# A change to a kernel

A Trainium2 kernel in raw Bass. Each change is traced through the code before it is run; then its result is given, and at the end why.

## The inputs

The reference program's inputs, by name, type and shape:

~~~text
x: float32 [3125, 256]
src: int32 [53125]
dst: int32 [53125]
edge_attr_10: float32 [53125, 10]
edge_attr_4: float32 [53125, 4]
L0_gnn_Wq: float32 [256, 256]
L0_gnn_bq: float32 [256]
L0_gnn_Wk: float32 [256, 256]
L0_gnn_bk: float32 [256]
L0_gnn_Wv: float32 [256, 256]
L0_gnn_bv: float32 [256]
L0_gnn_Ws: float32 [256, 256]
L0_gnn_bs: float32 [256]
L0_mix_Wqkv: float32 [1536, 256]
L0_mix_Wout: float32 [256, 512]
L0_mix_bout: float32 [256]
L0_ffn_gate_w: float32 [256, 8]
L0_ffn_gate_b: float32 [8]
L0_ffn_w1: float32 [8, 256, 1024]
L0_ffn_b1: float32 [8, 1024]
L0_ffn_w2: float32 [8, 1024, 256]
L0_ffn_b2: float32 [8, 256]
L1_gnn_w_00_0: float32 [64, 64]
L1_gnn_w_11_0: float32 [64, 64]
L1_gnn_w_01_1: float32 [64, 64]
L1_gnn_w_10_1: float32 [64, 64]
L1_gnn_fc_w1: float32 [10, 64]
L1_gnn_fc_w2: float32 [64, 1]
L1_mix_Wq: float32 [256, 256]
L1_mix_bq: float32 [256]
L1_mix_Wk: float32 [256, 256]
L1_mix_bk: float32 [256]
L1_mix_Wv: float32 [256, 256]
L1_mix_bv: float32 [256]
L1_mix_Wfc: float32 [256, 256]
L1_mix_bfc: float32 [256]
L1_ffn_W_gat: float32 [256, 16]
L1_ffn_att_src: float32 [4, 4]
L1_ffn_att_dst: float32 [4, 4]
L1_ffn_b_gat: float32 [16]
L1_ffn_ln_gamma: float32 [16]
L1_ffn_ln_beta: float32 [16]
L1_ffn_W1: float32 [4, 256, 512]
L1_ffn_b1: float32 [4, 512]
L1_ffn_W2: float32 [4, 512, 256]
L1_ffn_b2: float32 [4, 256]
L1_ffn_edge_index: int32 [2, 32768]
~~~

## The kernel

This version passes the check below. Parts that the changes do not touch are left out, as marked.

~~~python
import itertools
from contextlib import ExitStack
import concourse.bass as bass
from concourse import mybir
from concourse.bass import ds
F32 = mybir.dt.float32
I32 = mybir.dt.int32
BF = mybir.dt.bfloat16
ALU = mybir.AluOpType
ACT = mybir.ActivationFunctionType
AX = mybir.AxisListType
P = 128
N = 3125
D = 256
NB = (N + P - 1) // P
# ... lines 16 to 21 left out
NONODE = NPAD
E1 = 53125
C1 = (E1 + P - 1) // P
U = 8
T1 = C1 + NB - 1
G1 = (T1 + P - 1) // P
H1 = 8
EG = 32768
CG = EG // P
C2 = (CG + NB + U - 1) // U * U
# ... lines 32 to 44 left out
MH = 16
DH = 64
# ... lines 47 to 74 left out
def wide(ap, shape):
    return ap.to_broadcast(shape)
def make_constants(nc, k):
    with Scope(nc) as s:
        made = s.sem("constants_made")
        with nc.Block(no_gpsimd_drain=True) as block:
            @block.gpsimd
            def _(pool):
# ... lines 83 to 92 left out
                nc.gpsimd.iota(k.head_i[:, :], [[-1, H1]], base=H1, channel_multiplier=1).then_inc(made, 1)
# ... lines 94 to 97 left out
                nc.gpsimd.affine_select(out=k.step_mask[:, :], in_=k.step_mask[:, :], compare_op=ALU.is_gt, fill=0.0,
                                        base=1, pattern=[[-H1, 2 * U]], channel_multiplier=1).then_inc(made, 1)
                nc.gpsimd.affine_select(out=k.head_row[:, :], in_=k.head_row[:, :], compare_op=ALU.not_equal, fill=1.0,
                                        base=0, pattern=[[0, 2 * U], [-1, H1]], channel_multiplier=1).then_inc(made, 1)
                pool.wait_ge(made, 12)
                nc.gpsimd.affine_select(out=k.step_mask[:, :], in_=k.step_mask[:, :], compare_op=ALU.is_gt, fill=0.0,
                                        base=H1, pattern=[[H1, 2 * U]], channel_multiplier=-1).then_inc(made, 1)
# ... lines 105 to 112 left out
            def _(dve):
                v = nc.vector
                dve.wait_ge(made, 16)
                v.tensor_scalar(k.head_i[:, :], k.head_i[:, :], H1 - 1, None, ALU.bitwise_and).then_inc(made, 1)
# ... lines 117 to 123 left out
class Steps:
    def __init__(self, nc, s, k, name, pairs, chunks, groups, e):
        self.nc, self.k, self.pairs, self.chunks, self.groups, self.e = nc, k, pairs, chunks, groups, e
        row = s.sb(name + "last_i", [1, max(chunks, groups * P)], I32)
# ... lines 128 to 273 left out
def segment_softmax(nc, k, name, groups, heads, score, valid, starts, ends, scale, x1, xnT):
    J = groups * heads // 4
    with Scope(nc) as s:
# ... lines 277 to 292 left out
        with nc.Block(no_gpsimd_drain=True) as block:
# ... lines 294 to 326 left out
            def _(act):
# ... lines 328 to 330 left out
                nc.scalar.activation(x[:, :, :, :], x[:, :, :, :], ACT.Exp, scale=scale).then_inc(gone, 1)
# ... lines 332 to 500 left out
def normed_block(nc, k, act, b, slot, sem):
    nc.scalar.activation(slot, k.X[:, ds(b, 1), :].rearrange("p b d -> p (b d)"), ACT.Identity,
                         bias=k.shift[:, ds(b, 1)], scale=k.rstd[:, ds(b, 1)]).then_inc(sem, 1)
AT_COUNT, AT_CUTS, AT_MARK = 1, 5, 11
def project0(nc, k, pj, q_parts, kv_tab, pairs, e):
    PER = 5
    LASTT = NB // B5 - 1
    with Scope(nc) as s:
# ... lines 509 to 512 left out
        kv = s.sb("p0_kv", [P, B5, MH, DH])
# ... lines 514 to 533 left out
        with nc.Block(no_gpsimd_drain=True) as block:
            @block.scalar
            def _(act):
# ... lines 537 to 540 left out
                def turn(i, last=False):
                    for j in range(B5):
# ... lines 543 to 547 left out
                        nc.scalar.activation(kv[:, j, 0:K8, :], ps_m[:, 0:K8, :], ACT.Copy).then_inc(k_kept, 1)
# ... lines 549 to 590 left out
            def _(pe):
# ... lines 592 to 597 left out
                def product(j):
                    for q in range(4):
                        ins = nc.tensor.matmul(dots[:, q, :], kv[:, j, 8 + 2 * q:10 + 2 * q, :].rearrange("p h d -> p (h d)"),
                                               kv[:, j, 2 * q:2 * q + 2, :].rearrange("p h d -> p (h d)"),
# ... lines 602 to 644 left out
            def _(dve):
                v = nc.vector
                v.memset(zero[:, :], 0.0).then_inc(zeroed, 1)
                v.memset(kv[:, B5 - 1], 0.0).then_inc(zeroed, 1)
# ... lines 649 to 664 left out
                def turn(i, first=False, last=False):
                    c = Chain(dve, chain, i * (PER * B5))
                    for j in range(B5):
                        b = i * B5 + j
                        if not first:
# ... lines 670 to 683 left out
                        c.link(v.tensor_tensor(kv[:, j, K8:MH, :], ps_m[:, K8:MH, :], wide(st[:, 2, 0:K8].unsqueeze(2), [P, K8, DH]), ALU.mult))
# ... lines 685 to 705 left out
                turn(0, first=True)
# ... lines 707 to 744 left out
def blocks_of(nc, engine, e, i):
    def loaded(row):
        return nc.values_load_multi_w_load_instructions(
            row, engines=(engine,), min_val=0, max_val=NB - 1,
# ... lines 749 to 753 left out
Q4 = U // 2
B16 = 2 * U
RING = 8
AHEAD = 12
def attention(nc, k, e, q_parts, kv_tab, acc):
    HD = D // H1
    W = D + H1
    SCALE = float(HD ** -0.5)
    halves, duos = T1 // Q4, T1 // 2
    batches = -(-T1 // B16)
    NHOT, NEDGE, NROW = 4, 3, 4
    with Scope(nc) as s:
        kv = s.sb("at_kv", [P, RING * Q4, 2 * D + H1])
        rel_row = s.sb("at_rel_row", [P, NROW, Q4 * P], BF)
        away_n = s.sb("at_away_n", [P, Q4 * P], BF)
        away_e = s.sb("at_away_e", [P, Q4, P])
        hot_n = s.sb("at_hot_n", [P, NHOT, Q4 * P], BF)
        hot_e = s.sb("at_hot_e", [P, NEDGE, Q4, P])
        nothing = s.sb("at_nothing", [P, W], BF)
        first_hot = s.sb("at_first_hot", [P, 2])
        score = s.sb("at_score", [P, 2, B16, H1])
        below = s.sb("at_below", [P, B16, H1])
        flags = s.sb("at_flags", [P, 2, 2, P])
        link = s.sb("at_link", [H1, 2, 2, B16])
        runs = s.sb("at_runs", [P, 2, P])
        corner = s.sb("at_corner", [P, 2, B16])
        ends = s.sb("at_ends", [H1, 2, 36])
        pick = s.sb("at_pick", [P, 2, B16])
        enter = s.sb("at_enter", [P, 2])
        fall = s.sb("at_fall", [H1, 2])
        fade = s.sb("at_fade", [H1, 2])
        fade_diag = s.sb("at_fade_diag", [H1, H1])
        shrink = s.sb("at_shrink", [P, H1])
# ... lines 787 to 790 left out
        corners, entering, fading = ps_t[0:H1, 256:256 + 2 * B16], ps_t[:, 320:356], ps_t[:, 384:384 + H1]
        fwd, bwd = runs[:, 0, :], runs[:, 1, :]
        got = [s.sem(f"at_got{h}") for h in range(RING)]
        rowed = [s.sem(f"at_rowed{h}") for h in range(NROW // 2)]
        flagged = [s.sem(f"at_flagged{h}") for h in range(2)]
        (cleared, away, hotted, built, firsted, asked, multiplied, reduced, scored, turned, chain, cornered, crossed, linked, spread, maxed,
         fell, faded, squared, spanned, rescaled, returned, diffed, exped, weighted, summed, added) = (
            s.sem("at_" + q) for q in (
                "cleared", "away", "hotted", "built", "firsted", "asked", "multiplied", "reduced", "scored", "turned", "chain", "cornered",
                "crossed", "linked", "spread", "maxed", "fell", "faded", "squared", "spanned", "rescaled", "returned", "diffed", "exped",
                "weighted", "summed", "added"))
        weighed = s.sem("at_weighed")
        def slot(hh):
            return slice(hh % RING * Q4, hh % RING * Q4 + Q4)
        def halves_of(j):
            return list(range(4 * j, min(4 * j + 4, halves))) if 0 <= j < batches else []
# ... lines 807 to 823 stand in the diff
                        pool.wait_ge(multiplied, (t - AHEAD) // 2)
# ... lines 825 to 832 stand in the diff
                    if 2 * d >= halves:
                        return
                    if d >= NROW // 2:
                        sp.wait_ge(hotted, 2 * d - NROW + 2)
                    h = d % (NROW // 2)
                    sp.dma_start(rel_row[:, 2 * h:2 * h + 2, :].rearrange("p h n -> p (h n)"),
                                 wide(e.rel_rows[d * U:(d + 1) * U, :].rearrange("t e -> (t e)").rearrange("(a n) -> a n", a=1),
                                      [P, U * P])).then_inc(rowed[h], 16)
                for d in range(2):
                    rows(d)
                for j in range(batches):
                    rows(2 * j + 2)
                    if j >= 2:
                        sp.wait_ge(maxed, j - 1)
                    sp.dma_start(flags[:, j % 2].rearrange("p x e -> p (x e)"),
                                 wide(e.flags_tab[j * B16:(j + 1) * B16].rearrange("t x e -> t (x e)").unsqueeze(1),
                                      [B16, H1, 2 * P])).then_inc(flagged[j % 2], 16)
                    sp.dma_start(link[:, j % 2], wide(e.link_tab[:, j * B16:(j + 1) * B16].unsqueeze(0), [H1, 2, B16]),
                                 allow_slow_non_contiguous=True).then_inc(flagged[j % 2], 16)
                    rows(2 * j + 3)
            @block.scalar
            def _(act):
                a = nc.scalar.activation
                made = [0]
                def node_hot(hh):
                    if hh >= halves:
                        return
                    act.wait_ge(rowed[hh // 2 % (NROW // 2)], 16 * (hh // NROW + 1))
                    if hh:
                        act.wait_ge(hotted, hh)
                    if hh >= NHOT:
                        act.wait_ge(asked, 2 * (hh - NHOT) + 2)
                    a(away_n[:, :], rel_row[:, hh % NROW, :], ACT.Abs, bias=k.neg_col[:, :]).then_inc(away, 1)
                    made[0] += 1
                    act.wait_ge(away, made[0])
                    a(hot_n[:, hh % NHOT, :], away_n[:, :], ACT.Relu, bias=k.ones[:, 0:1], scale=-1.0).then_inc(hotted, 1)
                def first(j):
                    if j >= batches:
# ... lines 871 to 874 left out
                    a(first_hot[:, j % 2:j % 2 + 1], hot_n[:, 4 * j % NHOT, 0:1], ACT.Copy).then_inc(firsted, 1)
                def edge_hot(hh):
                    if hh >= halves:
                        return
                    if hh:
                        act.wait_ge(built, hh)
                    for u in range(Q4):
                        a(away_e[:, u, :], k.count_row[:, 0:P], ACT.Abs, bias=e.rel[:, hh * Q4 + u:hh * Q4 + u + 1], scale=-1.0).then_inc(away, 1)
                    made[0] += Q4
                    act.wait_ge(away, made[0])
# ... lines 885 to 890 stand in the diff
                for x in range(4, 8):
                    node_hot(x)
                for j in range(batches):
                    if j:
                        act.wait_ge(fell, j)
                        a(fade[:, j % 2:j % 2 + 1], fall[:, j % 2:j % 2 + 1], ACT.Exp, scale=SCALE).then_inc(faded, 1)
                    act.wait_ge(diffed, j + 1)
                    for x, hh in enumerate(halves_of(j)):
                        act.wait_ge(got[hh % RING], 16 * Q4 * (hh // RING + 1))
# ... lines 900 to 906 stand in the diff
                    node_hot(4 * j + 10)
                    edge_hot(4 * j + 4)
                    node_hot(4 * j + 11)
            @block.tensor
            def _(pe):
                where = {}
                def fetch(dd):
                    if dd >= duos:
                        return
                    i = dd // Q4
                    if dd % Q4 == 0:
# ... lines 918 to 923 left out
                    for u in range(2):
                        t = 2 * dd + u
                        b = where[i][Q4 * u + dd % Q4]
                        for n in range(3):
                            ins = nc.tensor.matmul(ps_q[dd % 3][:, u, :], hot_n[:, t // Q4 % NHOT, t % Q4 * P:(t % Q4 + 1) * P],
                                                   q_parts[:, ds(b, 1), n, :].rearrange("p a d -> p (a d)"), start=(n == 0), stop=(n == 2))
                    ins.then_inc(asked, 1)
                def attend(j, *xs):
                    for x in xs:
                        p = j * U + x
                        if j < 0 or p >= duos:
                            continue
                        if p >= 2:
                            pe.wait_ge(added, p - 1)
# ... lines 938 to 944 stand in the diff
                            t = 2 * p + u
                            if u == 0:
                                to = ps_a[p % 2][:, 0, 0:W]
                            else:
                                r = nc.s_assert_within(where[p // Q4][U + p % Q4], 0, 1,
                                                       skip_runtime_bounds_check_because="a step's block is its neighbour's or the next one")
                                to = ps_a[p % 2][:, ds(r, 1), 0:W].rearrange("p a w -> p (a w)")
                            nc.tensor.matmul(to, hot_e[:, t // Q4 % NEDGE, t % Q4, :], kv[:, t % (RING * Q4), D:2 * D + H1],
                                             start=(u == 0), stop=(u == 1), skip_group_check=True).then_inc(summed, 1)
                        if p % Q4 == Q4 - 1:
                            del where[p // Q4]
                for x in range(4):
                    fetch(x)
                for j in range(batches + 1):
# ... lines 959 to 970 left out
                    if j < batches:
# ... lines 972 to 974 left out
                    if j < batches:
# ... lines 976 to 985 left out
                        if j:
                            pe.wait_ge(squared, j)
                            nc.tensor.matmul(fading, k.ones[0:H1, :], fade_diag[:, :], start=True, stop=True).then_inc(spanned, 1)
            @block.vector
            def _(dve):
# ... lines 991 to 993 left out
                def load(i):
                    if 0 <= i < T1 // U:
                        base[i] = nc.values_load_multi_w_load_instructions(
                            e.step_row[0:1, i, 0:Q4], engines=(mybir.EngineType.DVE,), min_val=0, max_val=NB - 1,
                            skip_runtime_bounds_check_because="build_steps clamps every block to 0..NB-1")[1]
                def multiply(dd):
                    if dd >= duos:
                        return
                    hh, o = dd // 2, slot(dd // 2).start + dd % 2 * 2
                    dve.wait_ge(got[hh % RING], 16 * Q4 * (hh // RING + 1))
                    dve.wait_ge(asked, dd + 1)
                    rows = kv[:, o:o + 2, 0:D]
                    v.tensor_tensor(rows, rows, ps_q[dd % 3][:, :, :], ALU.mult).then_inc(multiplied, 1)
                def reduce(S, x):
                    if x >= len(S):
                        return
                    hh = S[x]
                    dve.wait_ge(multiplied, 2 * hh + 2)
                    v.tensor_reduce(score[:, hh // 4 % 2, x * Q4:(x + 1) * Q4, :],
                                    kv[:, slot(hh), 0:D].rearrange("p u (h d) -> p u h d", d=HD), AX.X, ALU.add).then_inc(reduced, 1)
                def weight(A, x):
                    if x >= len(A):
                        return
                    hh = A[x]
                    dve.wait_ge(exped, hh + 1)
                    rows = kv[:, slot(hh), D:2 * D].rearrange("p u (h d) -> p u h d", d=HD)
                    v.tensor_tensor(rows, rows, wide(kv[:, slot(hh), 2 * D:2 * D + H1].unsqueeze(3), [P, Q4, H1, HD]),
                                    ALU.mult).then_inc(weighted, 1)
                def add(j, x):
# ... lines 1023 to 1028 left out
                    to = acc[:, ds(base[p // Q4][p % Q4], 2), :]
                    v.tensor_tensor(to, to, ps_a[p % 2][:, :, 0:W], ALU.add).then_inc(added, 1)
                def rescale(j):
                    if j < 1 or j >= batches:
# ... lines 1033 to 1038 left out
                    wide_row = acc[:, ds(b, 1), 0:D].rearrange("p a (h d) -> p (a h) d", d=HD)
                    row = acc[:, ds(b, 1), D:W].rearrange("p a h -> p (a h)")
                    v.scalar_tensor_tensor(out=row, in0=shrink[:, :], scalar=1.0, in1=row, op0=ALU.add, op1=ALU.mult).then_inc(cleared, 1)
                    v.scalar_tensor_tensor(out=wide_row, in0=wide(shrink[:, :].unsqueeze(2), [P, H1, HD]), scalar=1.0, in1=wide_row,
# ... lines 1043 to 1051 left out
                for j in range(batches + 1):
                    S, A, i, at = halves_of(j), halves_of(j - 1), j - 1, U * j
                    last = j == batches
# ... lines 1055 to 1061 left out
                    if 1 <= i < batches:
# ... lines 1063 to 1078 left out
                    if not last and j:
                        v.tensor_copy(ends[:, h, 0:1], ends[:, 1 - h, B16:B16 + 1]).then_inc(cleared, 1)
                    reduce(S, 3)
                    if not last:
                        dve.wait_ge(reduced, S[-1] + 1)
                        v.tensor_tensor(x, x, wide(e.hole[:, j * B16:(j + 1) * B16].unsqueeze(2), [P, B16, H1]), ALU.add).then_inc(scored, 1)
                    add(i, 6)
                    add(i, 7)
                    if not last:
# ... lines 1088 to 1091 left out
                        v.tensor_tensor(corner[:, :, :], wide(runs.rearrange("p a e -> p (a e)")[:, P - 1:P + 1].unsqueeze(2), [P, 2, B16]),
                                        wide(k.step_mask[:, :].unsqueeze(1), [P, 2, B16]), ALU.mult).then_inc(cornered, 1)
                    if not last:
# ... lines 1095 to 1097 left out
                        v.tensor_tensor_scan(ends[:, h, 1:B16 + 1], link[:, h, 0, :], corners[:, 0:B16], ends[:, h, 0:1], ALU.add, ALU.max)
                        c.link(v.tensor_tensor_scan(ends[:, h, B16 + 1:2 * B16 + 1][:, ::-1], link[:, h, 1, ::-1], corners[:, B16:2 * B16][:, ::-1],
# ... lines 1100 to 1103 left out
                        c.link(v.tensor_tensor(pick[:, :, :], entering.rearrange("p (a t) -> p a t", t=18)[:, :, 0:B16],
                                               wide(k.step_mask[:, :].unsqueeze(1), [P, 2, B16]), ALU.mult))
# ... lines 1106 to 1108 left out
                        if j:
                            v.tensor_scalar(fall[:, h:h + 1], ends[:, h, 0:1], ends[:, h, B16 + 1:B16 + 2], 0.0, ALU.subtract,
# ... lines 1111 to 1113 left out
                        v.tensor_tensor(below[:, :, :], x, by_max.rearrange("p (t h) -> p t h", h=H1), ALU.subtract).then_inc(diffed, 1)
                        if j:
                            dve.wait_ge(faded, j)
                            v.scalar_tensor_tensor(out=fade_diag[:, :], in0=wide(fade[:, h:h + 1], [H1, H1]), scalar=-1.0,
                                                   in1=k.ident[0:H1, 0:H1], op0=ALU.add, op1=ALU.mult).then_inc(squared, 1)
                dve.wait_ge(added, duos)
def combine0(nc, k, acc, stats):
    with Scope(nc) as s:
# ... lines 1122 to 1125 left out
        rd = s.sb("c0_rd", [P, NB, H1])
# ... lines 1127 to 1129 left out
        HD = D // H1
        with nc.Block(no_gpsimd_drain=True) as block:
# ... lines 1132 to 1169 left out
            def _(dve):
# ... lines 1171 to 1175 left out
                c.link(v.tensor_scalar(rd[:, :, :], acc[:, 0:NB, D:D + H1], 1e-30, None, ALU.max))
# ... lines 1177 to 1180 left out
                def turn(i, last=False):
                    c = Chain(dve, chain, i * (3 * B5) + 2)
                    for j in range(B5):
                        b = i * B5 + j
                        xb = k.X[:, ds(b, 1), :].rearrange("p a d -> p (a d)")
                        ab = acc[:, ds(b, 1), 0:D].rearrange("p a (g d) -> p (a g) d", d=HD)
                        if not (last and j == B5 - 1):
                            keep(b + 1, (j + 1) % B5)
                        c.link(v.tensor_tensor(ab, ab, wide(rd[:, ds(b, 1), :].rearrange("p a g -> p (a g)").unsqueeze(2), [P, H1, HD]), ALU.mult))
# ... lines 1190 to 1220 left out
def experts0(nc, k, a, x0, buf, out_buf, pairs, pair, place_i):
    FC = FE // P
    TC = [(q * P, min(P, CAP - q * P)) for q in range((CAP + P - 1) // P)]
    w1, w2, b1, got = x0.w1, x0.w2, x0.b1, x0.got
    with Scope(nc) as s:
        b2 = s.sb("x0_b2", [P, 2, D])
        rows = s.sb("x0_rows", [P, 2, len(TC), D])
# ... lines 1228 to 1236 left out
        scatter = Scatter(s, "x0_sc_", SORT_SCATTER, RETURN_SCATTER)
        NL = 4 + len(TC)
        with nc.Block(no_gpsimd_drain=True) as block:
            @block.sync
            def _(sp):
                for i in range(0, NE // 2):
                    for j in range(2):
                        e = i * 2 + j
                        sp.wait_ge(used, e + 1)
                        for c, (o, n) in enumerate(TC):
                            sp.dma_start(rows[0:n, j, c, :], buf[ds(e * CAP + o, n), :]).then_inc(got[j], 16)
# ... lines 1248 to 1262 left out
            def _(pool):
                scatter.run(nc, k, pool, pairs, pair, place_i, pace=pace)
            @block.tensor
            def _(pe):
                pe.sem_inc(used, 2)
                def turn_rows(i, e, j):
                    pe.wait_ge(got[j], i * (16 * NL) + 16 * NL)
                    pe.wait_ge(kept, e + 1)
                    for c in range(KC):
                        for q, (o, n) in enumerate(TC):
                            ins = nc.tensor.transpose(ps_t[c][:, o:o + n], rows[0:n, j, q, c * P:(c + 1) * P], k.ident[0:n, 0:n])
                    ins.then_inc(turned, 1)
                def expert(i, j, last=False):
# ... lines 1276 to 1286 left out
                    for q, (o, n) in enumerate(TC):
# ... lines 1288 to 1301 left out
            def _(act):
                act.sem_inc(h_kept, 2)
                for i in range(0, NE // 2):
                    for j in range(2):
# ... lines 1306 to 1310 left out
                        for q, (o, n) in enumerate(TC):
# ... lines 1312 to 1315 left out
            def _(dve):
# ... lines 1317 to 1323 left out
                def turn(i, first=False, last=False):
                    for j in range(2):
# ... lines 1326 to 1328 left out
                        if not first:
                            dve.wait_ge(out[j], i * (16 * len(TC)))
                        for q, (o, n) in enumerate(TC):
# ... lines 1332 to 1334 left out
                turn(0, first=True)
# ... lines 1336 to 1338 left out
def return0(nc, k, out_buf, slot_i, factor, ef, angular, stats, pairs, pair, place_i, x0):
    with Scope(nc) as s:
# ... lines 1341 to 1348 left out
        scatter = Scatter(s, "re_sc_", RETURN_SCATTER, GRAM_SCATTER)
        with nc.Block(no_gpsimd_drain=True) as block:
# ... lines 1351 to 1365 left out
            def _(pool):
# ... lines 1367 to 1373 left out
                scatter.run(nc, k, pool, pairs, pair, place_i)
                ef.angles(pool, angular)
            @block.vector
            def _(dve):
# ... lines 1378 to 1383 left out
                for g in range(NB // B5):
                    yg, zg = y[:, g * B5:(g + 1) * B5, :], z[:, g * B5:(g + 1) * B5, :]
                    xg = k.X[:, g * B5:(g + 1) * B5, :]
                    S = [P, B5, D]
# ... lines 1388 to 1400 left out
RETURN_SCATTER = C2 // U - 8
GRAM_SCATTER = RETURN_SCATTER + 2
MIX_SCATTER = GRAM_SCATTER + 4
def sort_and_route(nc, k, edge_index, pairs, pair, place_i, buf, slot_i, factor, ef, x0):
    turns = C2 // U
# ... lines 1406 to 1409 left out
    with Scope(nc) as s:
# ... lines 1411 to 1417 left out
        given = work[:, 0:4 * CG].bitcast(I32).rearrange("p (a c) -> p a c", a=2)
        digit_i = work[:, 0:4 * C2].bitcast(I32).rearrange("p (a c) -> p a c", a=2)
        loop = s.sb("so_loop", [P, 2, NB])
        digit = s.sb("so_digit", [P, 2, C2], BF)
        count_h = s.sb("so_count_h", [P, P], BF)
        later = x0.space
        assert later.shape[1] == C2 // U - 2 * LENT
        def lo(i):
            return early[i // LENT][:, i % LENT] if i < 2 * LENT else later[:, i - 2 * LENT]
        hi = s.sb("so_hi", [P, C2, NH], BF)
        upto = s.sb("so_upto", [P, C2, NH])
# ... lines 1429 to 1438 left out
        scatter = Scatter(s, "so_sc_", 0, SORT_SCATTER)
# ... lines 1440 to 1444 left out
        S = [P, NB, NE]
# ... lines 1446 to 1458 left out
        got, iotas, chain, cleared, high, hot, counted, kept, tabled, summed, based = (
            s.sem("so_" + q) for q in ("got", "iotas", "chain", "cleared", "high", "hot", "counted", "kept", "tabled", "summed", "based"))
        turned, lowered, alike, ordered, begun, rounded, split, found, picked, ended, placed = (
            s.sem("so_" + q) for q in ("turned", "lowered", "alike", "ordered", "begun", "rounded", "split", "found", "picked", "ended",
# ... lines 1463 to 1466 left out
        asked, exped, chosen, ranked, routed, zeroed, emptied, ready = (
            s.sem("r0_" + q) for q in ("asked", "exped", "chosen", "ranked", "routed", "zeroed", "emptied", "ready"))
# ... lines 1469 to 1472 left out
        with nc.Block(no_gpsimd_drain=True) as block:
            @block.sync
            def _(sp):
                sp.dma_start(given[:, 0, :], dst_v).then_inc(got, 16)
                sp.dma_start(given[:, 1, :], src_v).then_inc(got, 16)
                sp.wait_ge(zeroed, 1)
                sp.dma_start(buf[0:SLOTS, :].rearrange("s d -> (s d)").rearrange("(p m r) -> p m r", p=P, r=run),
                             wide(sent_rows[:, 0:2, :].rearrange("p x d -> p (x d)")[:, 0:run].unsqueeze(1),
                                  [P, per_part // run, run])).then_inc(emptied, 16)
# ... lines 1482 to 1488 stand in the diff
                ef.load(sp, 0, ef.AHEAD)
                per = KC * FE * 2 // (U * P)
                for load, first in ((x0.load1, 2 * LENT), (x0.load2, 2 * LENT + 2 * per)):
                    for e in range(2):
                        sp.wait_ge(turned, 2 * (first + (e + 1) * per))
                        load(sp, e)
            @block.gpsimd
            def _(pool):
# ... lines 1497 to 1504 left out
                columns = scatter.turns * U
                def upto_turn(i):
                    return i if i <= NB else NB + (i - NB) * (columns - NB) // (turns - NB)
                for i in range(turns):
# ... lines 1509 to 1514 left out
                    for c in range(upto_turn(i), upto_turn(i + 1)):
                        if c >= 2 * U and c % U == 0:
                            pool.wait_ge(scatter.sent[c // U % 2], 16 * U * (c // U // 2))
                        pool.wait_ge(placed, max(c // U + 1, i))
                        scatter.one(nc, pairs, pair, place_i, c // U, c)
                for h in range(2):
                    pool.wait_ge(scatter.sent[h], 16 * U * (scatter.turns // 2))
# ... lines 1522 to 1524 left out
            def _(pe):
# ... lines 1526 to 1541 left out
                for i in range(turns):
                    pe.wait_ge(high, i // HP + 1)
# ... lines 1544 to 1609 left out
            def _(act):
                for i in range(turns):
# ... lines 1612 to 1615 left out
                    if 1 <= i <= NB:
# ... lines 1617 to 1619 left out
                        nc.scalar.activation(xT[:, (i - 1) % 2], ps_t[(i - 1) % 2][:, 0:KC, :], ACT.Copy).then_inc(kept_x, 1)
                    act.wait_ge(counted, i + 1)
                    nc.scalar.activation(upto[:, i * U:(i + 1) * U, :].rearrange("p u n -> p (u n)"), ps_c[i % 2], ACT.Copy).then_inc(kept, 1)
                act.wait_ge(asked, 1)
                nc.scalar.activation(rt[:, 1], rt[:, 0], ACT.Exp).then_inc(exped, 1)
                def row(b):
                    if b >= NB:
                        return
                    if b >= XR:
                        act.wait_ge(gone[b % XR], 16 * (b // XR))
                    normed_block(nc, k, act, b, sent_rows[:, b % XR, :], ready)
                act.wait_ge(emptied, 16)
                act.wait_ge(ended, 32)
                row(0)
                row(1)
                def lower(i):
                    h = i % 2
                    for q in range(2):
                        act.wait_ge(turned, 2 * i + q + 1)
                        if i >= 2:
                            act.wait_ge(sought, 2 * i - 3 + q)
                        nc.scalar.activation(lo_t[:, h, q * (U // 2):(q + 1) * (U // 2), :], ps_t[q][:, :, :], ACT.Copy).then_inc(lowered, 1)
                def round_start(i):
# ... lines 1643 to 1646 left out
                    nc.scalar.activation(part[:, h, :, 0, :], start[:, h], ACT.Copy).then_inc(rounded, 1)
                round_start(0)
                for i in range(turns):
# ... lines 1650 to 1652 left out
                    row(i + 2)
            @block.vector
            def _(dve):
# ... lines 1656 to 1660 left out
                v.tensor_copy(pair[:, 0:CG, 0], given[:, 0, :])
                v.tensor_copy(pair[:, 0:CG, 1], given[:, 1, :])
                v.memset(pair[:, CG:C2, 0], NONODE)
                c.link(v.memset(pair[:, CG:C2, 1], 0))
# ... lines 1665 to 1669 left out
                v.tensor_copy(pair[:, CG:CG + NB, 0], loop[:, 1, :])
                c.link(v.tensor_copy(pair[:, CG:CG + NB, 1], loop[:, 0, :]))
                c.link(v.tensor_scalar(digit_i[:, 0, :], pair[:, :, 0], P - 1, None, ALU.bitwise_and))
                c.link(v.tensor_scalar(digit_i[:, 1, :], pair[:, :, 0], 7, None, ALU.arith_shift_right))
# ... lines 1674 to 1678 left out
                for i in range(turns):
                    if i % HP == 0:
                        v.tensor_tensor(hi[:, i * U:(i + HP) * U, :], wide(count_h[:, 0:NH].unsqueeze(1), [P, HP * U, NH]),
                                        wide(digit[:, 1, i * U:(i + HP) * U].unsqueeze(2), [P, HP * U, NH]), ALU.is_equal).then_inc(high, 1)
# ... lines 1683 to 1692 left out
                dve.wait_ge(exped, 1)
# ... lines 1694 to 1766 left out
                    order(i)
                    if i + 1 < turns:
                        divide(i + 1)
                    if i >= 1:
                        finish(i - 1)
                    if i + 2 < turns:
                        begin(i + 2)
# ... lines 1774 to 1783 stand in the diff
            in_=pair[:, c, :], in_offset=None).then_inc(self.sent[i % 2], 16)
    def run(self, nc, k, pool, pairs, pair, place_i, pace=None):
# ... lines 1786 to 1799 stand in the diff
    LOADS = C1 * P // LD
    AHEAD = 4
    def __init__(self, nc, s, a, attr, emb, e, scale):
        Q, W2, T = self.Q, self.W2, self.TILES
        assert C1 * P % self.LD == 0 and T * 32 == P and 10 * W2 <= 32
        self.nc, self.a, self.e, self.scale, self.emb_loads = nc, a, e, scale, emb
        self.emb_space = s.sb("ef_emb", [P, 2, 2 * Q])
        self.emb = self.emb_space[:, :, :].rearrange("p a (b q) -> p (a b) q", q=Q)
# ... lines 1808 to 1830 left out
    def load(self, sp, first, last):
        for x in range(first, last):
# ... lines 1833 to 1862 left out
    def activate(self, act, ps_h, ps_r, hs):
        T = self.TILES
        SILU_NORM = 1.679177
        def take(x):
# ... lines 1867 to 1869 left out
            self.nc.scalar.activation(self.rad[:, x % 2, :], ps_r[x % 2][:, :], ACT.Copy,
                                      scale=float(SILU_NORM / 8.0 * self.scale)).then_inc(self.taken, 1)
        for x in range(self.LOADS):
            if x >= 2:
                act.wait_ge(self.radial, x - 1)
            for t in range(T):
                n = T * x + t
                act.wait_ge(self.hid, n + 1)
                self.nc.scalar.activation(hs[x % 2][:, t, :], ps_h[n % self.HB][:, :], ACT.Silu, scale=float(10.0 ** -0.5)).then_inc(self.acted, 1)
# ... lines 1879 to 1887 left out
def gram1(nc, k, x_tab, sums, e, ef, angular, factor, acc, pairs, pair, place_i):
    with Scope(nc) as s:
# ... lines 1890 to 1895 left out
        rows = s.sb("ef_rows", [P, G1, 4, P])
# ... lines 1897 to 1901 left out
        scatter = Scatter(s, "g1_sc_", GRAM_SCATTER, MIX_SCATTER)
        with nc.Block(no_gpsimd_drain=True) as block:
# ... lines 1904 to 1911 left out
            def _(pool):
# ... lines 1913 to 1916 left out
                scatter.run(nc, k, pool, pairs, pair, place_i)
# ... lines 1918 to 1926 left out
            def _(pe):
# ... lines 1928 to 1931 left out
                for i in range(0, NB // B5):
# ... lines 1933 to 1938 left out
                    if i < G1:
                        pe.wait_ge(made, i + 1)
                        for m in range(4):
                            ins = nc.tensor.transpose(bank[i][:, m, :], rows[:, i, m, :], k.ident[:, :])
# ... lines 1943 to 1950 left out
            def _(dve):
# ... lines 1952 to 1962 left out
                def make(g):
                    dve.wait_ge(by_step, 16 * G1)
                    v.tensor_tensor(rows[:, g], angular[:, g].rearrange("p e m -> p m e"),
# ... lines 1966 to 1986 left out
def mixer_matrix1(nc, k, sums, G, g_bias, pairs, pair, place_i):
    HD = 32
    with Scope(nc) as s:
# ... lines 1990 to 1997 left out
        scatter = Scatter(s, "m1x_sc_", MIX_SCATTER, C2 // U)
        wkT, wvT, wfcT = k.fcT
        bk, bv, bfc = (k.bias1[:, j * D:(j + 1) * D] for j in range(3))
        with nc.Block(no_gpsimd_drain=True) as block:
            @block.gpsimd
            def _(pool):
                scatter.run(nc, k, pool, pairs, pair, place_i)
# ... lines 2005 to 2034 left out
            def _(dve):
# ... lines 2036 to 2039 left out
                for h in range(P // HD):
                    v.memset(mask[h * HD:(h + 1) * HD, h * HD:(h + 1) * HD], 1.0 / N)
# ... lines 2042 to 2057 left out
def convolve(nc, k, e, x_tab, factor, acc):
    turns = T1 // U
    M = 64
    RT = 4
    with Scope(nc) as s:
# ... lines 2063 to 2069 left out
        counted = held[:, T1 + U:T1 + U + P // 4, :].rearrange("p t m -> p (t m)")
# ... lines 2071 to 2074 left out
        with nc.Block(no_gpsimd_drain=True) as block:
# ... lines 2076 to 2097 left out
            def _(act):
                for i in range(turns):
                    h = i % 2
                    act.wait_ge(got[i % RT], 16 * U * (i // RT + 1))
                    for u in range(U):
# ... lines 2103 to 2106 left out
                        for m in range(3):
                            ins = nc.scalar.activation(msg[:, h, u, D + m * M:D + (m + 1) * M], xg[:, i % RT, u, 0:M], ACT.Copy,
                                                       scale=factor[:, t:t + 1, 1 + m])
                        ins.then_inc(scaled, 1)
            @block.vector
            def _(dve):
                v = nc.vector
                S = [P, U, 3, M]
# ... lines 2115 to 2133 left out
                def add(i, blocks):
                    for u, b in enumerate(blocks):
                        t = i * U + u
                        dve.wait_ge(summed, t + 1)
                        for n in range(2):
                            if t:
                                dve.wait_ge(added, 2 * t + n - 1)
                            row = acc[:, ds(b, 1), n * D:(n + 1) * D].rearrange("p a w -> p (a w)")
                            v.tensor_tensor(row, row, ps[u % R][:, n * D:(n + 1) * D], ALU.add).then_inc(added, 1)
                v.tensor_copy(held[:, 0:T1, :], factor[:, 0:T1, :]).then_inc(kept, 1)
# ... lines 2144 to 2149 left out
                dve.wait_ge(added, 2 * T1)
# ... lines 2151 to 2432 left out
def gate_scores(nc, k, e, h_tab, d_parts, rows, score, x1, xnT, y_tab):
    turns = T2 // U
    RT = 4
    with Scope(nc) as s:
# ... lines 2437 to 2449 left out
        row = [s.sem(f"gs_row{h}") for h in range(2)]
# ... lines 2451 to 2453 left out
        with nc.Block(no_gpsimd_drain=True) as block:
# ... lines 2455 to 2489 left out
            def _(pe):
                pe.wait_ge(x1.got, x1.loads)
                def spread_row(i):
                    if i >= turns:
                        return
                    pe.wait_ge(row[i % 2], 16 * (i // 2 + 1))
# ... lines 2496 to 2517 left out
            def _(dve):
# ... lines 2519 to 2526 left out
                def add(i):
# ... lines 2528 to 2535 left out
                    v.tensor_copy(rows[:, i * U:(i + 1) * U, :], hg[:, g, :, 0:16]).then_inc(freed, 1)
# ... lines 2537 to 2560 left out
def gate_sums(nc, k, e, rows, weight, acc, x1, xnT):
    W = 16 + H2
    W3 = 64
    turns = T2 // U
# ... lines 2565 to 2572 left out
    with Scope(nc) as s:
# ... lines 2574 to 2582 left out
        with nc.Block(no_gpsimd_drain=True) as block:
# ... lines 2584 to 2607 left out
            def _(act):
                def slice_off(c, n):
# ... lines 2610 to 2613 left out
                    nc.scalar.activation(part[:, c % 2, :, n, 16:W], weight[:, c * CS:(c + 1) * CS, :], ACT.Copy).then_inc(cut, 1)
# ... lines 2615 to 2623 left out
            def _(dve):
# ... lines 2625 to 2627 left out
                def weigh(c):
                    at = slice(c * CS, (c + 1) * CS)
                    r = rows[:, at, :].rearrange("p t (g d) -> p t g d", d=NX)
                    v.tensor_tensor(r, r, wide(weight[:, at, :].unsqueeze(3), [P, CS, H2, NX]), ALU.mult).then_inc(left, 1)
# ... lines 2632 to 2670 left out
def top_two(nc, k, acc, row_cols, gates, y, back, y_tab):
    with Scope(nc) as s:
# ... lines 2673 to 2677 left out
        with nc.Block(no_gpsimd_drain=True) as block:
# ... lines 2679 to 2689 left out
            def _(dve):
                v = nc.vector
                c = Chain(dve, chain)
                row = lambda j: wide(row_cols[:, 16 * j:16 * j + 16].unsqueeze(1), S16)
# ... lines 2694 to 2730 left out
def experts1(nc, k, x1, y, back, y_tab, gates, out):
# ... lines 2732 to 2735 left out
    with Scope(nc) as s:
# ... lines 2737 to 2741 left out
        with nc.Block(no_gpsimd_drain=True) as block:
            @block.sync
            def _(sp):
                for x, b in enumerate(order):
# ... lines 2746 to 2748 left out
                    if b + RING1 < EARLY:
                        slot = b % RING1
                        sp.dma_start(y[:, slot].rearrange("p e d -> p (e d)"), y_tab[(b + RING1) * P:(b + RING1 + 1) * P, :]).then_inc(back[slot], 16)
# ... lines 2752 to 2845 left out
def program(nc, a, out):
    with Scope(nc) as s:
# ... lines 2848 to 2857 left out
        with Scope(nc) as g:
# ... lines 2859 to 2877 left out
            with Scope(nc) as side:
                angular = side.sb("ef_angular", [P, G1, P, 4])
                pair = side.sb("gating_pair", [P, C2, 2], I32)
# ... lines 2881 to 2911 left out
            with Scope(nc) as t:
                acc = t.sb("acc2", [P, NB, 16 + H2])
                with Scope(nc) as t2:
                    rows = t2.sb("gate_edge_rows", [P, G2 * P, 16])
# ... lines 2916 to 2932 left out
def kernel(**inputs):
# ... lines 2934 to 2938 left out
    pairs = np.full(((C1 + 1) * P, 2), NONODE, dst.dtype)
    pairs[:, 1] = 0
    pairs[0, 0] = -1
# ... lines 2942 to 2960 left out
~~~

## The check

Each version is built for the chip and then run in the instruction-level simulator with its race detector on. The run must end, and the outputs must be finite and agree with the reference within bounds. A version can fail by a data race, a semaphore race, a deadlock, NaN or inf, wrong values, a read of memory that it has not written, or a refusal by the build. The simulator fills memory that was never written with NaN and refuses most reads of bytes that still belong to an earlier tile.

## Change 1, to the kernel above

~~~diff
--- before.py
+++ after.py
@@ -807,17 +807,7 @@
         with nc.Block(no_gpsimd_drain=True) as block:
             @block.gpsimd
             def _(pool):
-                def weigh(j):
-                    hh = 4 * j + 2
-                    if hh >= halves:
-                        return
-                    pool.wait_ge(exped, hh + 1)
-                    rows = kv[:, slot(hh), D:2 * D].rearrange("p u (h d) -> p u h d", d=HD)
-                    nc.gpsimd.tensor_tensor(rows, rows, wide(kv[:, slot(hh), 2 * D:2 * D + H1].unsqueeze(3), [P, Q4, H1, HD]),
-                                            ALU.mult).then_inc(weighed, 1)
                 for t in range(T1):
-                    if t >= RING * Q4 and t % B16 == 1:
-                        weigh((t - RING * Q4) // B16)
                     if t >= RING * Q4:
                         pool.wait_ge(summed, t - RING * Q4 + 1)
                     if t >= AHEAD + 2:
@@ -825,8 +815,6 @@
                     nc.gpsimd.indirect_dma_start(
                         out=kv[:, t % (RING * Q4), 0:2 * D], out_offset=None, in_=kv_tab,
                         in_offset=bass.IndirectOffsetOnAxis(ap=e.src[:, t:t + 1], axis=0)).then_inc(got[t // Q4 % RING], 16)
-                for j in range((T1 - 2 - RING * Q4) // B16 + 1, batches):
-                    weigh(j)
             @block.sync
             def _(sp):
                 def rows(d):
@@ -885,6 +873,16 @@
                     if hh >= NEDGE:
                         act.wait_ge(summed, (hh - NEDGE + 1) * Q4)
                     a(hot_e[:, hh % NEDGE], away_e[:, :, :], ACT.Relu, bias=k.ones[:, 0:1], scale=-1.0).then_inc(built, 1)
+                def weigh(j, us):
+                    hh = 4 * j + 2
+                    if hh >= halves:
+                        return
+                    act.wait_ge(exped, hh + 1)
+                    for u in us:
+                        for h in range(H1):
+                            row = kv[:, hh % RING * Q4 + u, D + h * HD:D + (h + 1) * HD]
+                            ins = a(row, row, ACT.Copy, scale=kv[:, hh % RING * Q4 + u, 2 * D + h:2 * D + h + 1])
+                        ins.then_inc(weighed, 1)
                 for x in range(4):
                     node_hot(x)
                 edge_hot(0)
@@ -900,7 +898,9 @@
                         a(kv[:, slot(hh), 2 * D:W + D], below[:, x * Q4:(x + 1) * Q4, :], ACT.Exp, scale=SCALE).then_inc(exped, 1)
                     first(j + 1)
                     edge_hot(4 * j + 1)
+                    weigh(j, (0, 1))
                     node_hot(4 * j + 8)
+                    weigh(j, (2, 3))
                     edge_hot(4 * j + 2)
                     node_hot(4 * j + 9)
                     edge_hot(4 * j + 3)
@@ -938,7 +938,7 @@
                         nc.tensor.matmul(ps_a[p % 2][:, 1, 0:W], nothing[:, 0:P], nothing[:, :], start=True, stop=False, skip_group_check=True)
                         pe.wait_ge(built, p // 2 + 1)
                         if p // 2 % 4 == 2:
-                            pe.wait_ge(weighed, p // 8 + 1)
+                            pe.wait_ge(weighed, Q4 * (p // 8 + 1))
                         else:
                             pe.wait_ge(weighted, p // 8 * 3 + (0, 1, 0, 2)[p // 2 % 4] + 1)
                         for u in range(2):
@@ -1482,7 +1482,10 @@
                 sp.wait_ge(iotas, 2)
                 sp.dma_start(pairs[0:1, :], edge[0:1, 0, 0, :]).then_inc(ended, 16)
                 sp.dma_start(pairs[C2 * P + 1:(C2 + 1) * P, :].rearrange("(a r) b -> a r b", a=1), edge[:, 1, 0:P - 1, :]).then_inc(ended, 16)
-                sp.wait_ge(ended, 32)
+                sp.wait_ge(high, 1)
+                sp.dma_start(pairs[Scatter.FILLED * P + 1:C2 * P + 1, :].rearrange("(c p) b -> p c b", p=P),
+                             pair[:, Scatter.FILLED:C2, :]).then_inc(ended, 16)
+                sp.wait_ge(ended, 48)
                 sp.wait_ge(emptied, 16)
                 ef.weights(sp)
                 sp.wait_ge(turned, 4 * LENT)
@@ -1774,10 +1777,13 @@
                 finish(turns - 1)
                 dve.wait_ge(placed, turns)
 class Scatter:
+    FILLED = CG + NB
     def __init__(self, s, name, first, last):
         self.first, self.turns = first, last - first
         assert self.turns % 2 == 0
         self.sent = [s.sem(name + f"sent{h}") for h in range(2)]
+    def columns(self, i):
+        return range((self.first + i) * U, min((self.first + i + 1) * U, self.FILLED))
     def one(self, nc, pairs, pair, place_i, i, c):
         nc.gpsimd.indirect_dma_start(
             out=pairs, out_offset=bass.IndirectOffsetOnAxis(ap=place_i[:, c:c + 1], axis=0),
@@ -1786,14 +1792,13 @@
         for i in range(self.turns):
             if i >= 2:
                 pool.wait_ge(self.sent[i % 2], 16 * U * (i // 2))
-            for u in range(U):
-                c = (self.first + i) * U + u
+            for u, c in enumerate(self.columns(i)):
                 if pace is not None:
                     for sem, count in pace(i * U + u):
                         pool.wait_ge(sem, count)
                 self.one(nc, pairs, pair, place_i, i, c)
         for h in range(2):
-            pool.wait_ge(self.sent[h], 16 * U * (self.turns // 2))
+            pool.wait_ge(self.sent[h], 16 * sum(len(self.columns(i)) for i in range(h, self.turns, 2)))
 class EdgeRadial:
     Q, W2, TILES, HB = 512, 2, 4, 6
     LD = Q * W2 * TILES
~~~

### Trace

1. The diff, hunk by hunk.
- Hunk 1, Pool queue of `attention`: `weigh` leaves, with its `exped` wait and its `weighed` increments.
- Hunk 2: the tail loop of `weigh` leaves Pool.
- Hunk 3, ScalarE: a new `weigh(j, us)` on `kv` columns D..2D, one `weighed` increment per `u`.
- Hunk 4: two calls of it per batch.
- Hunk 5, TensorE: the wait becomes `Q4 * (p // 8 + 1)`.
- Hunk 6, SP queue of `sort_and_route`: a wait on `high`, a third DMA that increments `ended`, and SP's own wait goes from 32 to 48.
- Hunk 7, `Scatter`: `FILLED`, `columns`.
- Hunk 8: `run` skips padding columns and counts what it sent.

2. Constants. NB = 25, C1 = 416, T1 = 440, U = 8, Q4 = 4. So halves = 110, duos = 220, batches = 28. CG = 256, C2 = 288, FILLED = 281, and C2 // U = 36 turns.

3. Removed Pool waits. `pool.wait_ge(exped, hh + 1)` goes with the multiply. Did it also protect the gather that refills `kv`? The gather of column t still waits `summed` at t - 31 and `multiplied`. The sum for half 4j+2 waits `weighed`. ScalarE's `weigh` waits `exped`, `exped` follows `diffed`, and `diffed` follows the reduces. The refill is therefore still behind every reader through `summed`.

4. New ScalarE operands. `row` is `kv[:, slot + u, D + h*32 : D + (h+1)*32]`, shape [128, 32], fp32 in SBUF. `scale` is a [128, 1] column of the same tensor. The convolve code uses `ACT.Copy` with a [P, 1] scale in the same way, and the Trainium skill's ScalarE page allows per-partition pointer scales.
The scale bytes 2D..2D+8 come from `a(kv[:, slot(hh), 2 * D:W + D], ...)`, and W + D = 2D + 8 is the right range. The wait `exped >= hh + 1` stands between that write and the read. The V bytes are covered by the `got` wait of the same batch, earlier on the same queue.

5. Counts of `weighed`. Eight activations per `u`, the last carrying the increment; the skill describes the ScalarE queue as strict FIFO, and the eight rows are disjoint.
- j = 0: half 2 gives 2 + 2 = 4. TensorE at p = 4, 5 waits 4 * 1.
- j = 13: half 54, total 56. TensorE at p = 108 waits 4 * 14 = 56.
- j = 27: half 110 is not below 110, so nothing is issued, and p reaches at most 219, whose half is 109 (109 % 4 = 1). No wait is left unmet.

6. Can ScalarE now stand in a circle with TensorE? `weigh(j, (2, 3))` lies after `node_hot(4j + 8)`, which waits `asked`. TensorE needs it before summing half 4j+2. But that sum already waited `built >= p // 2 + 1 = 4j + 3`, produced by `edge_hot(4j + 2)`, which stands after `node_hot(4j + 8)` both before and after the change. `edge_hot(4j + 2)` itself waits `summed >= 16j`, which is about halves through 4j - 1 and needs only `weigh(j - 1)`. `edge_hot(4j + 3)` waits for half 4j, weighted by VectorE. So the move adds no new circular edge.

7. Scatter counts. `RETURN_SCATTER` = 28, `GRAM_SCATTER` = 30, `MIX_SCATTER` = 34. The last scatter covers turns 34 and 35: columns 272..279 and then `range(280, 281)`. Its final waits are 16 * 8 = 128 on `sent[0]` and 16 * 1 on `sent[1]`, equal to what is issued. The earlier scatters end at or below column 272 and keep full turns. The unchanged closing wait in `sort_and_route`, `16 * U * (scatter.turns // 2)`, is for turns well below 35, so it also stays exact.

8. The bytes of the third DMA. It writes rows 281*128 + 1 to 288*128 of `pairs`: 35969 to 36864. The source is `pair[:, 281:288, :]`, filled by `v.memset(pair[:, CG:C2, 0], NONODE)` and its twin; the loop copy afterwards touches only columns 256..280. `high` is incremented later on VectorE, after linked steps on `pair`. The two other edge DMAs write row 0 and rows 36865 upward, so their destinations are disjoint. The code computing `place_i` is left out; a column-stable order with `NONODE` last would put exactly these entries there, but this cannot be confirmed from the lines.

9. Who else waits on `ended`? SP now has `sp.wait_ge(ended, 48)`, the full sum of three DMAs, which is exact. In the ScalarE block of the same function stand `act.wait_ge(emptied, 16)` and `act.wait_ge(ended, 32)`, followed by `row(0)`. No hunk touches that line.
Before the change, 32 was the whole of the two edge DMAs, so only both completions could meet it. Now three DMAs each give 16, and 32 is a partial total.

10. Is the third DMA ordered behind the first two, or behind ScalarE's wait? SP issues the first two and then only `sp.wait_ge(high, 1)`. `high` comes from the VectorE comparison, and the printed lines give it no dependence on `ended`. Nothing makes SP wait for `ended >= 32` before the third `dma_start`, and nothing makes SP wait for ScalarE.
Does the shared SP queue give the order? The Trainium skill's DMA page says completion is not FIFO per issuing engine, and that two DMAs in flight on one semaphore let a wait pass on a mixture of their increments. For example, 16 from the row 0 DMA and 16 from the padding DMA add up to 32 too; partial +1 increments also mix.

11. What does the early pass expose? ScalarE proceeds to `normed_block` into `sent_rows`. Where `edge` lives is left out, so a data overwrite cannot be shown. The faulty wait itself does not depend on that: its threshold can be met by different sets of increments.
The many `counted` waits earlier on ScalarE make all three DMAs likely to be finished in time, but no printed wait turns that into an order.

12. Could SP's new `high` wait hang? The printed inputs to `high` are the `given` loads, which SP issues earlier. No printed VectorE wait before `high` asks for `ended`, so no deadlock is visible.

13. Weighing. The attention move and the scatter counts hold. The one fault found is `act.wait_ge(ended, 32)`, left at 32 while three unordered DMAs now feed `ended`. It is structural and present on every schedule, whereas any resulting overwrite depends on timing and on unseen lines. The forecast is a semaphore race in `sort_and_route`.

Verdict before the run: it fails with a semaphore race (chance of passing: 10 in 100).

### Result

The version failed with a semaphore race.

~~~text
SemaphoreRace: Activation (I-29483) waits for semaphore $138 so_ended >= 32, which can be met by SP (I-26800) (incremented it to 16), SP (I-26801) (incremented it to 32) and also by SP (I-26801) (incremented it to 32), SP (I-26803) (incremented it to 48): on hardware the wait may pass after either.
~~~

## Trying a fix

Steps 9 and 10 found this fault. The waiter I-29483 is `act.wait_ge(ended, 32)`; SP's I-26800 and I-26801 are likely the edge DMAs and I-26803 the added padding DMA. ScalarE must wait for all three, hence 48, as SP already does.

~~~diff
--- before.py
+++ after.py
@@ -1633,5 +1633,5 @@
                     normed_block(nc, k, act, b, sent_rows[:, b % XR, :], ready)
                 act.wait_ge(emptied, 16)
-                act.wait_ge(ended, 32)
+                act.wait_ge(ended, 48)
                 row(0)
                 row(1)
~~~

At 48 all three increments are needed, so no partial set can pass the wait. The third DMA needs only `high`, which VectorE raises without any printed need of ScalarE's later rows, so no deadlock is expected. The remaining risks are a left-out wait on `ended` and an overlap of the padding rows with an indirect scatter. The traced counts hold, so a pass is likely. Chance of passing: 85 in 100.

The patched version passed the check.

The run confirms that a wait for the full 48 removes the race and the check finds no second fault; the patched version was not run on a chip. The patch cures the fault. ScalarE's `row(0)` now also waits for the padding DMA, an overlap given up. A semaphore of its own for that DMA, with SP waiting on both, would have left the 32 a full total.

## Why change 1 failed

Before the change two `pairs` DMAs gave 16 each, so 32 was the whole total and only both complete could meet it. The deciding rule is on the Trainium skill's DMA page: completion is not FIFO per issuing engine, and DMAs in flight on one semaphore can mix their counts.

On a chip the wait could also pass early. Whether data is then spoiled is unclear and not run: where `edge` lives, and so what the wait protects ahead of `row(0)`, is left out.

The trace in hindsight. Steps 9 and 10 decided it, and they hold. Step 10's example of the row 0 and padding DMAs is one more pair than the message lists; no printed wait orders the long edge DMA before the padding DMA.

The recounts hold: 3 * 16 = 48; padding columns 281 to 287; rows 35969 to 36864; `weighed` ends at 27 * 4 = 108, which TensorE asks for at half 106.

Step 8's match of the padding rows to `place_i`, step 7's size of the first scatter (`SORT_SCATTER` is not printed) and step 11's reading of `edge` rest on left-out lines. The patched version keeps ScalarE's `weigh` and the shortened scatters, so the simulator accepts them; that settles nothing about the chip.

To carry over. When a change adds a DMA that increments an existing semaphore, list every wait on that semaphore on all engines: a threshold that was the full total becomes a partial sum, and the wait races unless something orders the new DMA after the old ones or after the wait.
